# A change to a kernel

A Trainium2 kernel in raw Bass. Each change is traced through the code before it is run; then its result is given, and at the end why.

## The inputs

The reference program's inputs, by name, type and shape:

~~~text
x: float32 [8, 256, 512]
ctx_2048: float32 [8, 256, 512]
L0_attn_Wq: float32 [2048, 512]
L0_attn_bq: float32 [2048]
L0_attn_Wk: float32 [512, 512]
L0_attn_bk: float32 [512]
L0_attn_Wv: float32 [512, 512]
L0_attn_bv: float32 [512]
L0_attn_Wo: float32 [512, 2048]
L0_xattn_ssm_kernel: float32 [32, 512]
L0_xattn_D: float32 [32]
L0_ffn_gate_w: float32 [1408, 512]
L0_ffn_up_w: float32 [1408, 512]
L0_ffn_down_w: float32 [512, 1408]
L0_ffn_gate_s: float32 [1408]
L0_ffn_up_s: float32 [1408]
L0_ffn_down_s: float32 [512]
L1_attn_Wqkv: float32 [512, 1536]
L1_attn_q_ln_scale: float32 [512]
L1_attn_k_ln_scale: float32 [512]
L1_attn_out_W: float32 [512, 512]
L1_xattn_gamma: float32 []
L1_ffn_Wr: float32 [512, 8]
L1_ffn_br: float32 [8]
L1_ffn_Wd: float32 [8, 512, 16]
L1_ffn_bd: float32 [8, 16]
L1_ffn_Wu: float32 [8, 16, 512]
L1_ffn_bu: float32 [8, 512]
~~~

## The kernel

This version passes the check below. Parts that the changes do not touch are left out, as marked.

~~~python
from contextlib import ExitStack
import concourse.bass as bass
from concourse import mybir
P = 128
B, S, D = 8, 256, 512
T = S // P
KT = D // P
EPS = 1e-5
RING = 3 * 2 * D
F32 = mybir.dt.float32
F32R = mybir.dt.float32r
ALU = mybir.AluOpType
# ... lines 13 to 17 left out
        self.sems = []
        self.x0 = ctx.enter_context(nc.sbuf_tensor("x0", [P, T, D], F32))
        self.ring = ctx.enter_context(nc.sbuf_tensor("ring", [P, RING], F32))
        self.ident = ctx.enter_context(nc.sbuf_tensor("ident", [P, P], F32))
# ... lines 22 to 24 left out
        self.sems.append(self.nc.alloc_semaphore(name=name))
        return self.sems[-1]
    def clear(self):
        self.nc.clear_and_free_semaphores(self.sems)
        self.nc.all_engine_barrier()
        self.sems = []
# ... lines 31 to 37 left out
def over_batches(eng, body, tail=None):
    for b in range(B):
        body(b, b % 2, b == 0, b == B - 1)
    if tail:
        tail(B, 0)
# ... lines 43 to 47 left out
    def __init__(self, core, name, ahead, parts):
        self.pieces = [(dram, hi, lo) for dram, (hi, lo) in zip(ahead.weights, parts, strict=True)]
        self.buf, self.depth, self.loaded = ahead.buf, ahead.depth, ahead.loaded
        self.hi_done = core.sem(f"{name}_hi_done")
        self.lo_done = core.sem(f"{name}_lo_done")
    def load(self, sp, start=0, end=None):
        for n in range(max(start, self.depth), end or len(self.pieces)):
            sp.wait_ge(self.lo_done, n - self.depth + 1)
            sp.dma_start(self.buf(n), self.pieces[n][0]).then_inc(self.loaded[n % self.depth], 16)
    def round_hi(self, act, start, end):
        for n in range(start, end):
            act.wait_ge(self.loaded[n % self.depth], 16 * (n // self.depth + 1))
            act.activation(self.pieces[n][1], self.buf(n), ACT.Copy).then_inc(self.hi_done, 1)
    def take_lo(self, dve, start, end):
        for n in range(start, end):
            dve.wait_ge(self.hi_done, n + 1)
            dve.tensor_tensor(self.pieces[n][2], self.buf(n), self.pieces[n][1], ALU.subtract).then_inc(self.lo_done, 1)
class Ahead:
    def __init__(self, core, name, src, weights=(), size=RING, depth=None):
        self.core, self.src, self.weights, self.size, self.depth = core, src, weights, size, depth or RING // size
        self.x_loaded = core.nc.alloc_semaphore(name=f"{name}_x_loaded0")
        self.loaded = [core.nc.alloc_semaphore(name=f"{name}_w_loaded{i}") for i in range(self.depth if weights else 0)]
# ... lines 70 to 83 left out
        self.core, self.src = core, src
        sb = lambda n, s, dt: ctx.enter_context(nc.sbuf_tensor(f"{name}_{n}", s, dt))
        self.x = [core.x0, sb("x1", [P, T, D], F32)]
        self.hi = [sb(f"xt_hi{u}", [P, KT, S], F32R) for u in range(2)]
        self.lo = [sb(f"xt_lo{u}", [P, KT, S], F32R) for u in range(2)]
        self.bank = ctx.enter_context(nc.psum_tensor(f"{name}_xt_psum", [P, 2, S], F32))
# ... lines 90 to 93 left out
    def load(self, sp, b, u):
        sp.dma_start(self.x[u][:], rows(self.src, b)).then_inc(self.loaded[u], 16)
    def wait_loaded(self, eng, b, u):
        eng.wait_ge(self.loaded[u], 16 * (b // 2) + 16 if ints(b) else 8 * (b - u) + 16)
    def turn(self, pe, b, u, halves=(0, 1)):
# ... lines 99 to 107 left out
    def round_hi(self, act, b, u, halves=(0, 1)):
        for r in halves:
            act.wait_ge(self.turned, 2 * b + r + 1)
            act.activation(self.hi[u][:, 2 * r:2 * r + 2, :], self.bank[:], ACT.Copy).then_inc(self.hi_done, 1)
    def take_lo(self, dve, b, u, halves=(0, 1)):
        for r in halves:
            dve.wait_ge(self.hi_done, 2 * b + r + 1)
            dve.tensor_tensor(self.lo[u][:, 2 * r:2 * r + 2, :], self.bank[:],
                              self.hi[u][:, 2 * r:2 * r + 2, :], ALU.subtract).then_inc(self.lo_done, 1)
# ... lines 117 to 121 left out
        self.core, self.dst = core, dst
        sb = lambda n, s: ctx.enter_context(nc.sbuf_tensor(f"{name}_{n}", s, F32))
# ... lines 124 to 134 left out
        self.stored = core.sem(f"{name}_stored")
# ... lines 136 to 143 left out
    def power(self, pool, b):
        pool.wait_ge(self.mv_done, T * b + T)
        wait_from(pool, self.y_done, T * b)
        pool.tensor_tensor(self.rstd[:], self.mv[:, :, 1], self.core.eps[:], ALU.add).then_inc(self.eps_added, 1)
        pool.wait_ge(self.eps_added, b + 1)
        pool.tensor_tensor(self.rstd[:], self.rstd[:], self.core.minus_half[:], ALU.pow).then_inc(self.rstd_done, 1)
# ... lines 150 to 157 left out
    def store(self, sp, b, row=None, r=None):
# ... lines 159 to 177 left out
H0, KVH, HD = 16, 4, 128
# ... lines 179 to 184 left out
def l0_keys_values(core, ahead, after, kv, x, bk, bv):
    nc = core.nc
    with ExitStack() as ctx:
        sb = lambda n, s, dt=F32: ctx.enter_context(nc.sbuf_tensor(n, s, dt))
        pb = lambda n, s: ctx.enter_context(nc.psum_tensor(n, s, F32))
        W = KVH * HD
        wk = [sb(f"wk_{x}", [P, KT, W], F32R) for x in ("hi", "lo")]
        wv = [sb(f"wv_{x}", [P, KT, W], F32R) for x in ("hi", "lo")]
        split = Split(core, "wkv", ahead, [(w[0][:, k:k + 2, :], w[1][:, k:k + 2, :]) for w in (wk, wv) for k in (0, 2)])
        xt = Transposed(core, ctx, "a1", x, ahead)
# ... lines 195 to 205 left out
        with nc.Block() as block:
# ... lines 207 to 268 left out
            def _(pe):
# ... lines 270 to 290 left out
                def body(b, u, first, last):
# ... lines 292 to 297 left out
                    if first:
                        pe.wait_ge(split.lo_done, len(split.pieces))
                    for t in range(T):
                        if not last:
# ... lines 302 to 314 stand in the diff
        xt = Transposed(core, ctx, "a2", x, ahead)
        norm = Norm(core, ctx, "n1", y)
        bq_col, bq1 = sb("bq_col", [P, H0]), sb("bq1", [P, H0])
        ex = [sb(f"ex{j}", [P, 2, S]) for j in range(2)]
# ... lines 319 to 326 stand in the diff
        q_mm, eq_done, mq_done, sq_done = (core.sem(n) for n in ("q_mm", "eq_done", "mq_done", "sq_done"))
        a_mm, dn_done, rn_done, at_done = (core.sem(n) for n in ("a_mm", "dn_done", "rn_done", "at_done"))
# ... lines 329 to 333 left out
        with nc.Block() as block:
            @block.sync
            def _(sp):
# ... lines 337 to 340 left out
                def body(b, u, first, last):
                    norm.store(sp, b)
                    if not last and not (ints(b) and b >= B - 2):
                        xt.load(sp, b + 2, u)
                for b in range(B - 1):
                    body(b, b % 2, b == 0, b == B - 2)
# ... lines 347 to 359 stand in the diff
                split.round_hi(act, 0, 2)
                def scale(b, p):
# ... lines 362 to 373 left out
                def body(b, u, first, last):
                    for p, attend, _ in steps(b, first):
# ... lines 376 to 379 left out
                        act.activation(ex[p % 2][:], ex[p % 2][:], ACT.Exp).then_inc(eq_done, 1)
                        if p in (4, 6) and not last:
# ... lines 382 to 391 stand in the diff
                dve.wait_ge(bq_loaded, 16)
                dve.tensor_scalar(bq1[:], bq_col[:], 1.0, None, ALU.add).then_inc(bq1_set, 1)
# ... lines 394 to 447 left out
            def _(pe):
# ... lines 449 to 490 left out
                def body(b, u, first, last):
                    xt.wait_ready(pe, b)
                    for p, now, before in steps(b, first):
# ... lines 494 to 500 left out
                        for c, r in now:
# ... lines 502 to 512 stand in the diff
NCOL = PAIRS * B
LB = D // P
HB = HI * B
PAD = P
WIN = 12 * B
# ... lines 518 to 525 stand in the diff
    nc = core.nc
    with nc.sbuf_tensor("kpad", [HC, PAD + D], F32) as kpad, nc.sbuf_tensor("dcol", [HC, 1], F32) as dcol:
        zeroed, loaded, added, stored = (core.sem(f"kpad_{n}") for n in ("zeroed", "loaded", "added", "stored"))
# ... lines 529 to 544 left out
def pair_rows(dram, p):
    return dram.rearrange("(b s) d -> s b d", b=B)[2 * HI * p:2 * HI * (p + 1)]
class MixerAhead(Ahead):
# ... lines 548 to 583 stand in the diff
        gu_ps = [pb(f"gu_ps{k}", [P, 2, S]) for k in range(2)]
        d_ps = [pb(f"d_ps{t}", [P, D]) for t in range(T)]
        xt_ps = pb("m_xt_ps", [P, 2, S])
# ... lines 587 to 598 stand in the diff
        gu_mm, sg_done, hm_done, hh_done, hl_done, d_mm, d_scaled, added = (s(n) for n in (
# ... lines 600 to 674 stand in the diff
                store(NB - 1)
                sp.wait_ge(stored[(NB - 1) % 3], 32 * ((NB - 1) // 3 + 1))
# ... lines 677 to 691 stand in the diff
                        pool.wait_ge(y2_done, p)
                    pool.tensor_tensor(rstd2[:], mv2[:, 1:2], core.eps[:, 0:1], ALU.add).then_inc(ve2_done, 1)
                    pool.wait_ge(ve2_done, p + 1)
                    pool.tensor_tensor(rstd2[:], rstd2[:], core.minus_half[:, 0:1], ALU.pow).then_inc(rstd2_done, 1)
                def block_power(m):
                    pool.wait_ge(mv3_done, T * m + T)
                    if m:
                        pool.wait_ge(y3_done, T * m)
# ... lines 700 to 710 stand in the diff
                        block_power(m - 1)
# ... lines 712 to 725 stand in the diff
                        if h >= 3:
                            act.wait_ge(pr_done, h - 2)
# ... lines 728 to 748 stand in the diff
                        if m:
                            act.wait_ge(gu_mm, NJ * m)
                        act.activation(xh[:, 2 * r:2 * r + 2, :], xt_ps[:], ACT.Copy).then_inc(xh_done, 1)
# ... lines 752 to 757 left out
                def round_h(m, j):
# ... lines 759 to 762 left out
                    act.activation(hh[n % 2][:], hm[:], ACT.Copy).then_inc(hh_done, 1)
                def conv(t):
# ... lines 765 to 781 stand in the diff
                        if t is not None:
# ... lines 783 to 786 left out
                    if t is not None and j != 0:
                        conv(t)
# ... lines 789 to 796 stand in the diff
                    dve.wait_ge(low_done, h + 1)
                    dve.tensor_tensor(around(y, 0, WIN, 5), around(y, 0, WIN, 5), around(q, 4 * B, B, 5), ALU.mult)\
# ... lines 799 to 805 stand in the diff
                    dve.wait_ge(fold_done, 3 * h + 1)
                    dve.tensor_tensor(around(y, WIN, WIN, 2), around(y, WIN, WIN, 2), around(y, 3 * WIN, WIN, 2), ALU.add)\
                       .then_inc(fold_done, 1)
                    dve.wait_ge(fold_done, 3 * h + 2)
                    dve.tensor_tensor(at(1), at(1), at(2), ALU.add).then_inc(fold_done, 1)
                    dve.wait_ge(fold_done, 3 * h + 3)
# ... lines 812 to 824 left out
                def pair_apply(p):
                    m, t = divmod(p, T)
                    r = xb[m % 3][:, t, :]
                    dve.wait_ge(rstd2_done, p + 1)
                    dve.tensor_scalar(r, r, mv2[:, 0:1], rstd2[:], ALU.subtract, ALU.mult).then_inc(y2_done, 1)
# ... lines 830 to 860 left out
                def apply(m):
                    dve.wait_ge(rstd3_done, m + 1)
                    r = xb[m % 3]
                    for t in range(T):
                        dve.tensor_scalar(r[:, t, :], r[:, t, :], mv3[:, t, 0:1], rstd3[:, t:t + 1],
                                          ALU.subtract, ALU.mult).then_inc(y3_done, 1)
                def conv(t):
                    if t % 2 and 3 <= t <= NU + 1:
# ... lines 869 to 881 stand in the diff
                        if m:
# ... lines 883 to 897 left out
            def _(pe):
                tr_free = []
                def turn(src, sem, freed):
                    if tr_free:
                        pe.wait_ge(*tr_free.pop())
                    for k in range(LB):
                        last = pe.transpose(tr[:, k, :], src[k], core.ident[:])
# ... lines 905 to 933 stand in the diff
                    if t < NU:
                        unit(t)
# ... lines 936 to 963 left out
                def down(m, j):
                    n = NJ * m + j
                    if m == 0:
                        pe.wait_ge(split.lo_done, 3 * j + 3)
# ... lines 968 to 970 left out
                    for t in range(T):
                        ts = slice(t * P, (t + 1) * P)
# ... lines 973 to 979 stand in the diff
                        if m:
                            down(m - 1, NJ - 1)
# ... lines 982 to 994 left out
NG, GH = 4, 4
# ... lines 996 to 1003 left out
        sb = lambda n, s, dt=F32: ctx.enter_context(nc.sbuf_tensor(n, s, dt))
        pb = lambda n, s: ctx.enter_context(nc.psum_tensor(n, s, F32))
        w = [sb(f"wqkv_{x}", [P, KT, 3, D], F32R) for x in ("hi", "lo")]
        wo = [sb(f"wout_{x}", [P, KT, D], F32R) for x in ("hi", "lo")]
        split = Split(core, "wqkvo", ahead, [[part[:, k:k + 2, i, :] for part in w] for i in range(3) for k in (0, 2)]
                      + [[part[:, k:k + 2, :] for part in wo] for k in (0, 2)])
        norm = Norm(core, ctx, "n4", y)
        xb = [core.x0, sb("d_x1", [P, T, D])]
        xh = [sb(f"d_xt_hi{u}", [P, KT, S], F32R) for u in range(2)]
        xl = [sb(f"d_xt_lo{u}", [P, KT, S], F32R) for u in range(2)]
# ... lines 1014 to 1030 left out
        sums = [sb(f"sums{i}", [P, T, GH]) for i in range(2)]
# ... lines 1032 to 1046 left out
        x_loaded = [ahead.x_loaded, s("x_loaded1")]
# ... lines 1048 to 1050 left out
        rq_done, kn_done, q_turned, k_turned = s("rq_done"), s("kn_done"), s("q_turned"), s("k_turned")
        q_copied, k_copied = s("q_copied"), s("k_copied")
# ... lines 1053 to 1076 left out
                def load(b):
                    sp.dma_start(xb[b % 2][:], rows(x, b)).then_inc(x_loaded[b % 2], 16)
# ... lines 1079 to 1377 left out
                def turn_q(b, t, n=0):
                    in_spare(2 if b else t, n, q_copied, T * b + t + 1)
                    pe.wait_ge(p_free[unit_bank(b, 0, t)], unit_count(b, 0, t))
                    for g in range(NG):
                        last = pe.transpose(q_bank(b, t)[:, g, :], qn[t][:, g * P:(g + 1) * P], core.ident[:])
                    last.then_inc(q_turned, 1)
# ... lines 1384 to 1478 left out
HT = P // CX
XSCALE = CX ** -0.5
NQ = D // P
# ... lines 1482 to 1486 left out
        sb = lambda n, s, dt=F32: ctx.enter_context(nc.sbuf_tensor(n, s, dt))
        pb = lambda n, s: ctx.enter_context(nc.psum_tensor(n, s, F32))
        norm = Norm(core, ctx, "n5", y)
# ... lines 1490 to 1492 left out
        parts = {n: sb(f"e_{n}", [P, T, D], F32R) for n in ("xh", "xl", "ch", "cl")}
# ... lines 1494 to 1499 left out
        sums = [sb(f"e_sums{i}", [P, HT, NQ]) for i in range(2)]
# ... lines 1501 to 1509 left out
        x_loaded, c_loaded, g_loaded = [ahead.x_loaded, s("x1")], [ahead.loaded[0], s("c1")], s("g_loaded")
# ... lines 1511 to 1514 left out
        c_turned, m_read, s_mm, nb_done, e_done = (s(n) for n in (
            "c_turned", "m_read", "s_mm", "nb_done", "e_done"))
# ... lines 1517 to 1535 left out
        def take_lo(eng, b, u, n):
            hi, done, lo, src, mine = (("xh", xh_done, "xl", xs, xl_done) if n == "xl"
                                       else ("ch", ch_done, "cl", cs, cl_done))
            eng.wait_ge(done, b + 1)
            eng.tensor_tensor(parts[lo][:], src[u][:], parts[hi][:], ALU.subtract).then_inc(mine, 1)
# ... lines 1541 to 1544 left out
                def load(b, u):
                    sp.dma_start(xs[u][:], rows(x, b)).then_inc(x_loaded[u], 16)
                    sp.dma_start(cs[u][:], rows(ctx_in, b)).then_inc(c_loaded[u], 16)
# ... lines 1548 to 1609 left out
                def context(b, u, r):
                    act.wait_ge(c_turned, 2 * b + r + 1)
                    wait_from(act, v_mm, T * (b - 1))
                    act.activation(vt[u][:, 2 * r:2 * r + 2, :].rearrange("p k s -> p (k s)"), m_ps[:], ACT.Copy)\
                       .then_inc(m_read, 1)
# ... lines 1615 to 1792 left out
        sb = lambda n, s, dt=F32: ctx.enter_context(nc.sbuf_tensor(n, s, dt))
        pb = lambda n, s: ctx.enter_context(nc.psum_tensor(n, s, F32))
        norm = Norm(core, ctx, "n6", y)
# ... lines 1796 to 1819 left out
        x_loaded, xr_loaded = [ahead.x_loaded, s("x1")], [s("xr0"), s("xr1")]
# ... lines 1821 to 1830 left out
                def load(b, u):
                    sp.dma_start(xs[u][:], rows(x, b)).then_inc(x_loaded[u], 16)
# ... lines 1833 to 1882 left out
                def body(b, u, first, last):
                    if not last:
                        turned(b + 1, 1 - u)
                    if not first:
                        hidden(b - 1, 1 - u)
                    exponential(b)
# ... lines 1889 to 2020 left out
def decoder(nc, x, ctx, ctx_rev, wqT, bq, wkT, bk, wvT, bv, woT, ssm_kernel, d_skip, gateT, upT, downT, gate_s,
            up_s, down_s, wqkv, q_scale, k_scale, wout, gamma, wr, br, wdn, bd, wup, bu, out):
    with ExitStack() as stack:
        core = Core(nc, stack)
        between = [nc.dram_tensor(f"x_after_{i}", (B * S, D), F32, kind="Internal").ap() for i in range(1, 6)]
        padded = nc.dram_tensor("padded_kernels", (HC, PAD + D), F32, kind="Internal").ap()
        to_kv = Ahead(core, "a1", x, kv_weights(wkT, wvT), 2 * D)
        to_attention = Ahead(core, "a2", x, qo_weights(wqT, woT), 2 * D)
        to_mixer = MixerAhead(core, "b", ctx_rev, ffn_weights(gateT, upT, downT), D, 3)
        to_causal = Ahead(core, "d", between[2], qkvo_weights(wqkv, wout), 2 * D)
        to_cross = Ahead(core, "e", between[3], [rows(ctx, 0)], 2 * D)
# ... lines 2032 to 2042 stand in the diff
        l1_experts(core, to_experts, between[4], out, wr, br, wdn, bd, wup, bu)
def kernel(x, ctx_2048, L0_attn_Wq, L0_attn_bq, L0_attn_Wk, L0_attn_bk, L0_attn_Wv, L0_attn_bv, L0_attn_Wo,
# ... lines 2045 to 2056 left out
    context = tokens(ctx_2048)
# ... lines 2058 to 2073 left out
    args = [nc.dram_tensor(name, a.shape, mybir.dt.from_np(a.dtype), kind="ExternalInput").ap()
            for name, a in arrays.items()]
    args.append(nc.dram_tensor("out_x", (B * S, D), F32, kind="ExternalOutput").ap())
    decoder(nc, *args)
    return run(nc, [arrays], core_ids=[0]).results[0]["out_x"].reshape(B, S, D)
~~~

## The check

Each version is built for the chip and then run in the instruction-level simulator with its race detector on. The run must end, and the outputs must be finite and agree with the reference within bounds. A version can fail by a data race, a semaphore race, a deadlock, NaN or inf, wrong values, a read of memory that it has not written, or a refusal by the build. The simulator fills memory that was never written with NaN and refuses most reads of bytes that still belong to an earlier tile.

## Change 1, to the kernel above

~~~diff
--- before.py
+++ after.py
@@ -302,13 +302,13 @@
                             xt.turn(pe, b + 1, 1 - u, [t])
                         project(wv, v_ps, v_mm, v_done, b, u, [t])
                 over_batches(pe, body, lambda b, u: products(b - 1))
-def l0_attention(core, ahead, after, kv, x, y, bq):
+def l0_attention(core, ahead, after, kv, x, y, bq, first_heads):
     nc = core.nc
     NP = H0 // 2
     with ExitStack() as ctx:
         sb = lambda n, s, dt=F32: ctx.enter_context(nc.sbuf_tensor(n, s, dt))
         pb = lambda n, s: ctx.enter_context(nc.psum_tensor(n, s, F32))
-        wq = [sb(f"wq_{x}", [P, KT, H0 * HD], F32R) for x in ("hi", "lo")]
+        wq = first_heads.wq
         wo = [sb(f"wo_{x}", [P, H0, D], F32R) for x in ("hi", "lo")]
         split = Split(core, "wqo", ahead, [part for p in range(NP) for part in (
             [w[:, :, 2 * p * HD:(2 * p + 2) * HD] for w in wq], [w[:, 2 * p:2 * p + 2, :] for w in wo])])
@@ -319,8 +319,11 @@
         at = sb("at", [P, T, 2 * HD])
         rn = sb("rn", [P, T, 2])
         th, tl = sb("th", [P, 2, S], F32R), sb("tl", [P, 2, S], F32R)
-        q_ps = [pb(f"q_ps{j}", [P, 2, S]) for j in range(2)]
-        a_ps = [pb(f"a_ps{t}", [P, 2, 256]) for t in range(T)]
+        q_pair, a_pair = pb("q_ps", [P, 2, 2, S]), pb("a_ps", [P, T, 2, 256])
+        q_ps = [q_pair[:, j, :, :] for j in range(2)]
+        a_ps = [a_pair[:, t, :, :] for t in range(T)]
+        y_ps = [pair[:].rearrange("p j h n -> p j (h n)") for pair in (q_pair, a_pair)]
+        c_bank = xt.bank[:].rearrange("p k (t n) -> p (k t) n", t=T)
         t_ps = pb("t_ps", [P, 2, S])
         o_ps = [pb(f"o_ps{t}", [P, D]) for t in range(T)]
         bq_loaded, bq1_set = core.sem("bq_loaded"), core.sem("bq1_set")
@@ -347,13 +350,23 @@
                 sp.wait_ge(norm.stored, 16)
                 after.load_x(sp)
                 after.load_weights(sp)
+                sp.wait_ge(q_mm, NP * B)
+                first_heads.windows(sp, 0)
+                first_heads.windows(sp, 1)
+                first_heads.context(sp, 2)
                 body(B - 1, 1, False, True)
+                first_heads.windows(sp, 2)
                 sp.wait_ge(norm.stored, 16 * B)
+                first_heads.queries(sp, 0)
+                first_heads.queries(sp, 1)
+                first_heads.windows(sp, 3)
             @block.gpsimd
             def _(pool):
-                def body(b, u, first, last):
+                for b in range(B - 1):
                     norm.power(pool, b)
-                over_batches(pool, body)
+                for h in range(4):
+                    first_heads.products(pool, h)
+                norm.power(pool, B - 1)
             @block.scalar
             def _(act):
                 xt.round_hi(act, 0, 0)
@@ -382,10 +395,20 @@
                             xt.round_hi(act, b + 1, 1 - u, [p // 2 - 2])
                         for c, r in attend:
                             scale(c, r)
+                            if b == B - 1 and p == NP - 1:
+                                act.wait_ge(q_mm, NP * B)
+                                first_heads.copy_c(act, 0, c_bank)
                             round_t(c, r)
                 def tail(b, u):
                     scale(b - 1, NP - 1)
+                    for h in range(2):
+                        first_heads.squares(act, h)
                     round_t(b - 1, NP - 1)
+                    first_heads.copy_c(act, 1, c_bank)
+                    for h in range(2, 4):
+                        first_heads.squares(act, h)
+                    for t in range(4):
+                        first_heads.copy_y(act, t, y_ps[t % 2])
                 over_batches(act, body, tail)
             @block.vector
             def _(dve):
@@ -502,11 +525,19 @@
                             turn(c, r)
                         if p in (3, 5) and not last:
                             xt.turn(pe, b + 1, 1 - u, [(p - 3) // 2])
+                        if p == 5 and last:
+                            first_heads.turn_c(pe, 0, c_bank)
                 def tail(b, u):
                     attend(b - 1, NP - 1)
                     project_out(b - 1, NP - 2)
                     turn(b - 1, NP - 1)
+                    pe.wait_ge(first_heads.c_copied, 1)
+                    first_heads.turn_c(pe, 1, c_bank)
                     project_out(b - 1, NP - 1)
+                    for t in range(4):
+                        if t >= 2:
+                            pe.wait_ge(first_heads.ys_done, t - 1)
+                        first_heads.unit(pe, t, y_ps[t % 2])
                 over_batches(pe, body, tail)
 HC, HI = 32, 8
 PAIRS = HI * (HI + 1) // 2
@@ -518,8 +549,10 @@
 EXT = 3 * B
 XCOL = 4 * WIN + HB
 NU = 2 * HC
-UP = 13
+UP = 12
+UP_PIECES = 10
 SLOTS_WITH_UNIT = (0, 1, 3, 4, 5, 7, 8, 9)
+FIRST_SLOTS = (0, 1, 2, 3, 4, 5, 7, 8, 9)
 NB = HC // 4
 LAST_TICK = 4 * (HC // 2 - 1) + 8
 def pad_kernels(core, kernel, dskip, padded):
@@ -548,36 +581,143 @@
     def load_x(self, sp):
         for p in range(2):
             sp.dma_start(self.core.x0[:, p, :], pair_rows(self.src, p)).then_inc(self.x_loaded, 16)
+def around(tile, first, step, count):
+    whole = tile if len(tile.ap) == 3 else tile.rearrange("p k r n -> p k (r n)")
+    start = whole[:, :, first:first + 1]
+    return bass.AP(tensor=start.tensor, offset=start.offset,
+                   ap=[list(start.ap[0]), list(start.ap[1]), [step, count], [1, HB]])
+SHARED = 2 * 4 * KT * H0 * HD
+class Convolution:
+    def __init__(self, core, start, ahead, x, ctx_rev, padded):
+        self.core, self.ahead = core, ahead
+        self.x, self.ctx_rev, self.padded = x, ctx_rev, padded
+        place = [start]
+        def take(name, shape, dt=F32):
+            tile = core.nc.alloc_sbuf_tensor_at(name, shape, dt, offset=place[0])
+            size = 4
+            for n in shape[1:]:
+                size *= n
+            place[0] += size
+            return tile
+        self.wq = [take(f"wq_{i}", [P, KT, H0 * HD], F32R) for i in ("hi", "lo")]
+        assert place[0] == start + SHARED
+        place[0] = start
+        self.wd_lo = take("wd_lo", [P, NJ, D], F32R)
+        place[0] -= 2 * 4 * LB * XCOL
+        self.early = [take(f"ccy{k}", [P, LB, XCOL]) for k in (2, 3)]
+        self.steady = [take(f"ccy{k}", [P, LB, XCOL]) for k in range(2)]
+        self.ct = take("ct", [P, LB, 2, 2, HB])
+        self.toep = [take(f"toep{k}", [P, D]) for k in range(2)]
+        self.xb = [take(f"m_x{k}", [P, T, D]) for k in range(2)]
+        self.crow = take("c_row", [P, D])
+        self.qt = [take(f"qt{k}", [P, LB, 2, HB]) for k in range(2)]
+        self.ot = take("ot", [P, LB, P])
+        self.xh = take("m_xt_hi", [P, KT, S], F32R)
+        assert place[0] <= start + SHARED
+        self.sems = []
+        def s(n):
+            self.sems.append(core.nc.alloc_semaphore(name="m_" + n))
+            return self.sems[-1]
+        self.c_loaded, self.toep_loaded = s("c_loaded"), [s("toep_loaded0"), s("toep_loaded1")]
+        self.q_loaded = [[s(f"q_loaded{k}{t}") for t in range(T)] for k in range(3)]
+        self.c_turned, self.c_copied, self.cc_done, self.sq_done = s("c_turned"), s("c_copied"), s("cc_done"), s("sq_done")
+        self.conv_mm, self.ys_done, self.ot_done = s("conv_mm"), s("ys_done"), s("ot_done")
+        self.stored = [s(f"stored{k}") for k in range(3)]
+    def ccy(self, h):
+        return self.early[h % 2] if h in (2, 3) else self.steady[h % 2]
+    def wait_free(self, eng, h):
+        if h >= 4:
+            eng.wait_ge(self.ot_done, h - 3 if h < 6 else h - 1)
+    def windows(self, sp, h):
+        row = self.padded[h:h + 1, 1:1 + D]
+        if h >= 2:
+            sp.wait_ge(self.conv_mm, 2 * h - 2)
+        sp.dma_start(self.toep[h % 2][:], bass.AP(tensor=row.tensor, offset=row.offset, ap=[[1, P], [1, D]]))\
+          .then_inc(self.toep_loaded[h % 2], 16)
+    def queries(self, sp, p):
+        m, t = divmod(p, T)
+        if m >= 3:
+            sp.wait_ge(self.stored[m % 3], 32 * (m // 3))
+        elif m == 2:
+            sp.wait_ge(self.c_turned, 2)
+        xb = (self.xb + [self.core.x0])[m % 3]
+        sp.dma_start(xb[:, t, :], pair_rows(self.x, p)).then_inc(self.q_loaded[m % 3][t], 16)
+    def context(self, sp, p):
+        if p > 2:
+            sp.wait_ge(self.c_turned, p)
+        sp.dma_start(self.crow[:], pair_rows(self.ctx_rev, p)).then_inc(self.c_loaded, 16)
+    def products(self, pool, h):
+        p = h // 2
+        c, out = self.ct[:, :, h % 2, :, :], self.ccy(h)
+        self.wait_free(pool, h)
+        pool.wait_ge(self.c_copied, p + 1)
+        pool.tensor_tensor(out[:, :, 0:HB // 2], c[:, :, 0, 0:HB // 2], c[:, :, 0, HB // 2:HB], ALU.mult)
+        pool.tensor_tensor(out[:, :, HB // 2:HB // 2 + 3 * HB].rearrange("p k (r n) -> p k r n", r=3),
+                           around(c, 0, 0, 3), around(c, 5 * B, B, 3), ALU.mult).then_inc(self.cc_done, 1)
+    def copy_c(self, act, p, bank):
+        act.wait_ge(self.c_turned, p + 1)
+        if p:
+            act.wait_ge(self.cc_done, 2 * p)
+            act.wait_ge(self.sq_done, 2 * p)
+        act.activation(self.ct[:].rearrange("p k h r n -> p (k h) r n"),
+                       bank.rearrange("p k (h n) -> p (k h) n", h=2).unsqueeze(2).to_broadcast([P, 2 * LB, 2, HB]),
+                       ACT.Copy).then_inc(self.c_copied, 1)
+    def squares(self, act, h):
+        self.wait_free(act, h)
+        act.wait_ge(self.c_copied, h // 2 + 1)
+        act.activation(self.ccy(h)[:, :, NCOL - HB:NCOL], self.ct[:, :, h % 2, 0, :], ACT.Square).then_inc(self.sq_done, 1)
+    def copy_y(self, act, t, yp):
+        h, half = divmod(t, 2)
+        act.wait_ge(self.conv_mm, t + 1)
+        y = self.ccy(h)[:, 2 - 2 * half:4 - 2 * half, :]
+        slots = yp[:, :, HB // 2:NCOL].rearrange("p k (r n) -> p k r n", r=4)
+        act.activation(y[:, :, 0:HB].rearrange("p k (r n) -> p k r n", r=2),
+                       yp[:, :, 0:HB // 2].unsqueeze(2).to_broadcast([P, 2, 2, HB // 2]), ACT.Copy)
+        act.activation(around(y, WIN, WIN, 4), slots, ACT.Copy)
+        act.activation(around(y, WIN + HB, WIN, 3)[:, :, :, 0:EXT], slots[:, :, 0:3, 0:EXT], ACT.Copy)\
+           .then_inc(self.ys_done, 1)
+    def turn_c(self, pe, p, bank):
+        pe.wait_ge(*((self.ahead.x_loaded, 32) if p < 2 else (self.c_loaded, 16 * (p - 1))))
+        src = self.core.x0[:, p, :] if p < 2 else self.crow[:]
+        for k in range(LB):
+            last = pe.transpose(bank[:, k, :], src[:, k * P:(k + 1) * P], self.core.ident[:])
+        last.then_inc(self.c_turned, 1)
+    def unit(self, pe, t, yp):
+        h, half = divmod(t, 2)
+        if half == 0:
+            pe.wait_ge(self.cc_done, h + 1)
+            pe.wait_ge(self.sq_done, h + 1)
+            pe.wait_ge(self.toep_loaded[h % 2], 16 * (h // 2) + 16)
+        for lo in (2 - 2 * half, 3 - 2 * half):
+            for li in range(lo + 1):
+                last = pe.matmul(yp[:, lo % 2, 0:NCOL], self.toep[h % 2][:, (lo - li) * P:(lo - li + 1) * P],
+                                 self.ccy(h)[:, li, 0:NCOL], start=(li == 0), stop=(li == lo))
+        last.then_inc(self.conv_mm, 1)
 INTER = 1408
 NJ = INTER // P
 def ffn_weights(gateT, upT, downT):
     return [piece for j in range(NJ) for piece in (
         blocks_of(gateT, 0, KT, slice(j * P, (j + 1) * P)), blocks_of(upT, 0, KT, slice(j * P, (j + 1) * P)),
         blocks_of(downT, j, 1, slice(0, D)))]
-def l0_mixer(core, ahead, after, x, y, ctx_rev, padded, gs, us, ds):
+def l0_mixer(core, ahead, after, cv, x, y, gs, us, ds):
     nc = core.nc
     with ExitStack() as ctx:
         sb = lambda n, s, dt=F32: ctx.enter_context(nc.sbuf_tensor(n, s, dt))
         pb = lambda n, s: ctx.enter_context(nc.psum_tensor(n, s, F32))
         wg = [sb(f"wg_{x}", [P, KT, INTER], F32R) for x in ("hi", "lo")]
         wu = [sb(f"wu_{x}", [P, KT, INTER], F32R) for x in ("hi", "lo")]
-        wd = [sb(f"wd_{x}", [P, NJ, D], F32R) for x in ("hi", "lo")]
+        wd = [sb("wd_hi", [P, NJ, D], F32R), cv.wd_lo]
         split = Split(core, "wgud", ahead, [part for j in range(NJ) for part in (
             [w[:, :, j * P:(j + 1) * P] for w in wg], [w[:, :, j * P:(j + 1) * P] for w in wu],
             [w[:, j:j + 1, :] for w in wd])])
         gs_col, us_col, ds_row = sb("gs_col", [P, NJ]), sb("us_col", [P, NJ]), sb("ds_row", [P, D])
-        xb = [sb("m_x0", [P, T, D]), sb("m_x1", [P, T, D]), core.x0]
-        crow = sb("c_row", [P, D])
-        ct = sb("ct", [P, LB, 2, 2, HB])
-        qt = [sb("qt0", [P, LB, 2, HB]), sb("qt1", [P, LB, 2, HB]),
-              core.ring[:, 3 * D:4 * D].rearrange("p (k r n) -> p k r n", k=LB, r=2)]
-        toep = [sb(f"toep{k}", [P, D]) for k in range(2)]
-        ccy = [sb(f"ccy{k}", [P, LB, XCOL]) for k in range(2)]
+        xb = cv.xb + [core.x0]
+        qt = cv.qt + [core.ring[:, 3 * D:4 * D].rearrange("p (k r n) -> p k r n", k=LB, r=2)]
         low = core.ring[:, 4 * D:4 * D + LB * 3 * HB].rearrange("p (k r n) -> p k r n", k=LB, r=3)
-        ot = sb("ot", [P, LB, P])
+        ot, xh = cv.ot, cv.xh
         st2, mv2, rstd2 = sb("m_st2", [P, 6]), sb("m_mv2", [P, 2]), sb("m_rstd2", [P, 1])
         st3, mv3, rstd3 = sb("m_st3", [P, T, 6]), sb("m_mv3", [P, T, 2]), sb("m_rstd3", [P, T])
-        xh, xl = sb("m_xt_hi", [P, KT, S], F32R), sb("m_xt_lo", [P, KT, S], F32R)
+        xl = sb("m_xt_lo", [P, KT, S], F32R)
         sg, hm = sb("sg", [P, S]), sb("hm", [P, S])
         hh = [sb(f"hh{k}", [P, S], F32R) for k in range(2)]
         hl = [sb(f"hl{k}", [P, S], F32R) for k in range(2)]
@@ -587,12 +727,10 @@
         tr = pb("m_tr_ps", [P, LB, P])
         yp = pb("yp", [P, 2, 512])
         s = lambda n: core.sem("m_" + n)
-        c_loaded, q_loaded = s("c_loaded"), [[s(f"q_loaded{k}{t}") for t in range(T)] for k in range(3)]
-        toep_loaded, scales_loaded = [s("toep_loaded0"), s("toep_loaded1")], s("scales_loaded")
-        c_turned, q_turned, o_turned = s("c_turned"), s("q_turned"), s("o_turned")
-        c_copied, q_copied, o_added = s("c_copied"), s("q_copied"), s("o_added")
-        cc_done, sq_done, conv_mm, ys_done = s("cc_done"), s("sq_done"), s("conv_mm"), s("ys_done")
-        low_done, pr_done, fold_done, ot_done = s("low_done"), s("pr_done"), s("fold_done"), s("ot_done")
+        q_loaded, ot_done, stored = cv.q_loaded, cv.ot_done, cv.stored
+        scales_loaded = s("scales_loaded")
+        q_turned, o_turned, q_copied, o_added = s("q_turned"), s("o_turned"), s("q_copied"), s("o_added")
+        low_done, pr_done, fold_done = s("low_done"), s("pr_done"), s("fold_done")
         st2_done, mv2_done, ve2_done, rstd2_done, y2_done = (s(n) for n in (
             "st2_done", "mv2_done", "ve2_done", "rstd2_done", "y2_done"))
         x_turned, xh_done, xl_done = s("x_turned"), s("xh_done"), s("xl_done")
@@ -600,75 +738,58 @@
             "gu_mm", "sg_done", "hm_done", "hh_done", "hl_done", "d_mm", "d_scaled", "added"))
         st3_done, mv3_done, ve3_done, rstd3_done, y3_done = (s(n) for n in (
             "st3_done", "mv3_done", "ve3_done", "rstd3_done", "y3_done"))
-        stored = [s(f"stored{k}") for k in range(3)]
-        def around(tile, first, step, count):
-            whole = tile if len(tile.ap) == 3 else tile.rearrange("p k r n -> p k (r n)")
-            start = whole[:, :, first:first + 1]
-            return bass.AP(tensor=start.tensor, offset=start.offset,
-                           ap=[list(start.ap[0]), list(start.ap[1]), [step, count], [1, HB]])
         def schedule():
-            for t in range(UP):
-                yield None, None, t
             t = UP
             for m in range(NB):
                 for j in range(NJ):
-                    if j in SLOTS_WITH_UNIT and t <= LAST_TICK:
+                    if j in (FIRST_SLOTS if m == 0 else SLOTS_WITH_UNIT) and t <= LAST_TICK:
                         yield m, j, t
                         t += 1
                     else:
                         yield m, j, None
-        def pieces(m, j, t):
-            if m is None:
-                return range(t, t + 1)
-            return range(UP + 2 * j, min(UP + 2 * j + 2, len(split.pieces))) if m == 0 else range(0)
+        def pieces(m, j):
+            return range(UP_PIECES + 2 * j + (j > 6), UP_PIECES + 2 * j + 2 + (j >= 6)) if m == 0 else range(0)
         def heads_at(t):
             return (t + 1) // 2 if t % 2 and 3 <= t <= 2 * HC - 3 else None
         with nc.Block() as block:
             @block.sync
             def _(sp):
-                def windows(h):
-                    row = padded[h:h + 1, 1:1 + D]
-                    if h >= 2:
-                        sp.wait_ge(conv_mm, 2 * h - 2)
-                    sp.dma_start(toep[h % 2][:], bass.AP(tensor=row.tensor, offset=row.offset, ap=[[1, P], [1, D]]))\
-                      .then_inc(toep_loaded[h % 2], 16)
-                def queries(p):
-                    m, t = divmod(p, T)
-                    if m >= 3:
-                        sp.wait_ge(stored[m % 3], 32 * (m // 3))
-                    elif m == 2:
-                        sp.wait_ge(c_turned, 2)
-                    sp.dma_start(xb[m % 3][:, t, :], pair_rows(x, p)).then_inc(q_loaded[m % 3][t], 16)
-                def context(p):
-                    if p > 2:
-                        sp.wait_ge(c_turned, p)
-                    sp.dma_start(crow[:], pair_rows(ctx_rev, p)).then_inc(c_loaded, 16)
                 def store(m):
                     sp.wait_ge(y3_done, T * m + T)
                     for t in range(T):
                         sp.dma_start(pair_rows(y, T * m + t), xb[m % 3][:, t, :]).then_inc(stored[m % 3], 16)
-                windows(0)
-                windows(1)
-                for p in range(3):
-                    queries(p)
-                context(2)
+                def piece(n):
+                    if n + split.depth < len(split.pieces):
+                        split.load(sp, n + split.depth, n + split.depth + 1)
+                cv.queries(sp, 2)
+                cv.queries(sp, 3)
                 sp.dma_start(gs_col[:], gs).then_inc(scales_loaded, 16)
                 sp.dma_start(us_col[:], us).then_inc(scales_loaded, 16)
                 sp.dma_start(ds_row[:], ds.partition_broadcast(P)).then_inc(scales_loaded, 16)
+                piece(0)
+                cv.windows(sp, 4)
+                piece(1)
+                cv.context(sp, 3)
+                piece(2)
+                cv.windows(sp, 5)
+                piece(3)
+                piece(4)
+                cv.windows(sp, 6)
+                piece(5)
+                cv.context(sp, 4)
+                for n in range(6, UP_PIECES):
+                    piece(n)
                 for m, j, t in schedule():
-                    if t is not None and t % 2 == 0 and 2 <= t // 2 + 1 < HC:
-                        windows(t // 2 + 1)
-                    if t is not None and t % 4 == 2 and 3 <= (t + 6) // 4 < HC // 2:
-                        context((t + 6) // 4)
+                    if t is not None and t % 2 == 0 and t // 2 + 1 < HC:
+                        cv.windows(sp, t // 2 + 1)
+                    if t is not None and t % 4 == 2 and (t + 6) // 4 < HC // 2:
+                        cv.context(sp, (t + 6) // 4)
                     if m is not None and j == 2 and m >= 1:
                         store(m - 1)
-                    if t is not None and t % 4 == 2 and 3 <= (t + 2) // 4 + 1 < HC // 2 and (t + 2) // 4 + 1 < 4:
-                        queries((t + 2) // 4 + 1)
-                    if t is not None and t % 4 == 3 and 4 <= (t + 1) // 4 < HC // 2:
-                        queries((t + 1) // 4)
-                    for n in pieces(m, j, t):
-                        if n + split.depth < len(split.pieces):
-                            split.load(sp, n + split.depth, n + split.depth + 1)
+                    if t is not None and t % 4 == 3 and (t + 1) // 4 < HC // 2:
+                        cv.queries(sp, (t + 1) // 4)
+                    for n in pieces(m, j):
+                        piece(n)
                 for k in range(2):
                     sp.wait_ge(stored[(NB - 2 - k) % 3], 32 * ((NB - 2 - k) // 3 + 1))
                 after.load_weights(sp)
@@ -677,15 +798,6 @@
                 after.load_x(sp)
             @block.gpsimd
             def _(pool):
-                def products(h):
-                    p = h // 2
-                    c, out = ct[:, :, h % 2, :, :], ccy[h % 2]
-                    if h >= 2:
-                        pool.wait_ge(ot_done, h - 1)
-                    pool.wait_ge(c_copied, p + 1)
-                    pool.tensor_tensor(out[:, :, 0:HB // 2], c[:, :, 0, 0:HB // 2], c[:, :, 0, HB // 2:HB], ALU.mult)
-                    pool.tensor_tensor(out[:, :, HB // 2:HB // 2 + 3 * HB].rearrange("p k (r n) -> p k r n", r=3),
-                                       around(c, 0, 0, 3), around(c, 5 * B, B, 3), ALU.mult).then_inc(cc_done, 1)
                 def pair_power(p):
                     pool.wait_ge(mv2_done, p + 1)
                     if p:
@@ -700,11 +812,14 @@
                     pool.tensor_tensor(rstd3[:], mv3[:, :, 1], core.eps[:], ALU.add).then_inc(ve3_done, 1)
                     pool.wait_ge(ve3_done, m + 1)
                     pool.tensor_tensor(rstd3[:], rstd3[:], core.minus_half[:], ALU.pow).then_inc(rstd3_done, 1)
-                products(0)
-                products(1)
+                cv.products(pool, 4)
+                cv.products(pool, 5)
+                pair_power(0)
+                pair_power(1)
+                cv.products(pool, 6)
                 for m, j, t in schedule():
                     if t is not None and heads_at(t):
-                        products(heads_at(t))
+                        cv.products(pool, heads_at(t))
                     if t is not None and t % 4 == 3 and t >= 7:
                         pair_power((t - 7) // 4)
                     if m is not None and j == 1 and m >= 1:
@@ -712,14 +827,6 @@
                 block_power(NB - 1)
             @block.scalar
             def _(act):
-                def copy_c(p):
-                    act.wait_ge(c_turned, p + 1)
-                    if p:
-                        act.wait_ge(cc_done, 2 * p)
-                        act.wait_ge(sq_done, 2 * p)
-                    act.activation(ct[:].rearrange("p k h r n -> p (k h) r n"),
-                                   tr[:].rearrange("p k (h n) -> p (k h) n", h=2).unsqueeze(2).to_broadcast([P, 2 * LB, 2, HB]),
-                                   ACT.Copy).then_inc(c_copied, 1)
                 def copy_q(p):
                     act.wait_ge(q_turned, p + 1)
                     for h in (2 * p, 2 * p + 1):
@@ -728,21 +835,6 @@
                         half = tr[:, :, h % 2 * HB:h % 2 * HB + HB]
                         act.activation(qt[h % 3][:], half.unsqueeze(2).to_broadcast([P, LB, 2, HB]), ACT.Copy)\
                            .then_inc(q_copied, 1)
-                def squares(h):
-                    if h >= 2:
-                        act.wait_ge(ot_done, h - 1)
-                    act.wait_ge(c_copied, h // 2 + 1)
-                    act.activation(ccy[h % 2][:, :, NCOL - HB:NCOL], ct[:, :, h % 2, 0, :], ACT.Square).then_inc(sq_done, 1)
-                def copy_y(t):
-                    h, half = divmod(t, 2)
-                    act.wait_ge(conv_mm, t + 1)
-                    y = ccy[h % 2][:, 2 - 2 * half:4 - 2 * half, :]
-                    slots = yp[:, :, HB // 2:NCOL].rearrange("p k (r n) -> p k r n", r=4)
-                    act.activation(y[:, :, 0:HB].rearrange("p k (r n) -> p k r n", r=2),
-                                   yp[:, :, 0:HB // 2].unsqueeze(2).to_broadcast([P, 2, 2, HB // 2]), ACT.Copy)
-                    act.activation(around(y, WIN, WIN, 4), slots, ACT.Copy)
-                    act.activation(around(y, WIN + HB, WIN, 3)[:, :, :, 0:EXT], slots[:, :, 0:3, 0:EXT], ACT.Copy)\
-                       .then_inc(ys_done, 1)
                 def round_x(m):
                     for r in range(2):
                         act.wait_ge(x_turned, 2 * m + r + 1)
@@ -765,17 +857,39 @@
                     if t % 4 == 0 and t // 4 < HC // 2:
                         copy_q(t // 4)
                     if t < NU:
-                        copy_y(t)
+                        cv.copy_y(act, t, yp[:])
                     if heads_at(t):
-                        squares(heads_at(t))
+                        cv.squares(act, heads_at(t))
                     if t % 4 == 1 and (t + 3) // 4 < HC // 2:
-                        copy_c((t + 3) // 4)
-                copy_c(0)
-                squares(0)
-                squares(1)
+                        cv.copy_c(act, (t + 3) // 4, tr[:])
+                copy_q(0)
+                split.round_hi(act, 0, 1)
+                cv.copy_y(act, 4, yp[:])
+                copy_q(1)
+                split.round_hi(act, 1, 2)
+                cv.copy_y(act, 5, yp[:])
+                cv.copy_c(act, 2, tr[:])
+                split.round_hi(act, 2, 3)
+                cv.squares(act, 4)
+                cv.copy_y(act, 6, yp[:])
+                split.round_hi(act, 3, 4)
+                cv.squares(act, 5)
+                cv.copy_y(act, 7, yp[:])
+                split.round_hi(act, 4, 6)
+                cv.copy_y(act, 8, yp[:])
+                copy_q(2)
+                split.round_hi(act, 6, 7)
+                cv.copy_y(act, 9, yp[:])
+                cv.copy_c(act, 3, tr[:])
+                split.round_hi(act, 7, 8)
+                cv.copy_y(act, 10, yp[:])
+                split.round_hi(act, 8, 9)
+                cv.copy_y(act, 11, yp[:])
+                cv.squares(act, 6)
+                split.round_hi(act, 9, 10)
                 act.wait_ge(scales_loaded, 48)
                 for m, j, t in schedule():
-                    for n in pieces(m, j, t):
+                    for n in pieces(m, j):
                         split.round_hi(act, n, n + 1)
                     if m is not None and j == 0:
                         round_x(m)
@@ -789,8 +903,8 @@
             @block.vector
             def _(dve):
                 def terms(h):
-                    y, q = ccy[h % 2][:], qt[h % 3][:]
-                    dve.wait_ge(ys_done, 2 * h + 2)
+                    y, q = cv.ccy(h)[:], qt[h % 3][:]
+                    dve.wait_ge(cv.ys_done, 2 * h + 2)
                     dve.wait_ge(q_copied, h + 1)
                     dve.tensor_tensor(low, around(y, WIN + 3 * B, WIN - B, 3), around(q, 3 * B, -B, 3), ALU.mult)\
                        .then_inc(low_done, 1)
@@ -799,7 +913,7 @@
                        .then_inc(pr_done, 1)
                 def sums(h):
                     p, base = h // 2, h % 2 * HB
-                    y = ccy[h % 2][:]
+                    y = cv.ccy(h)[:]
                     at = lambda k: y[:, :, k * WIN:k * WIN + HB]
                     dve.wait_ge(pr_done, h + 1)
                     dve.tensor_tensor(around(y, WIN, WIN, 3), around(y, WIN, WIN, 3), low, ALU.add).then_inc(fold_done, 1)
@@ -869,13 +983,34 @@
                         sums((t - 3) // 2)
                     if t % 4 == 3 and t >= 7:
                         pair_statistics((t - 7) // 4)
-                    if t % 4 == 0 and t >= 8:
+                    if t % 4 == 0 and t > UP:
                         pair_apply((t - 8) // 4)
                     if t % 2 == 0 and 2 <= t <= NU:
                         terms(t // 2 - 1)
+                terms(0)
+                sums(0)
+                split.take_lo(dve, 0, 1)
+                terms(1)
+                sums(1)
+                split.take_lo(dve, 1, 2)
+                terms(2)
+                sums(2)
+                pair_statistics(0)
+                split.take_lo(dve, 2, 3)
+                terms(3)
+                sums(3)
+                pair_apply(0)
+                split.take_lo(dve, 3, 5)
+                pair_statistics(1)
+                split.take_lo(dve, 5, 7)
+                pair_apply(1)
+                terms(4)
+                split.take_lo(dve, 7, 8)
+                sums(4)
+                split.take_lo(dve, 8, 10)
                 dve.wait_ge(scales_loaded, 48)
                 for m, j, t in schedule():
-                    for n in pieces(m, j, t):
+                    for n in pieces(m, j):
                         split.take_lo(dve, n, n + 1)
                     if m is not None and j == 0:
                         lo_x(m, 0)
@@ -905,29 +1040,19 @@
                     last.then_inc(sem, 1)
                     tr_free.append(freed)
                 def turn_c(p):
-                    pe.wait_ge(*((ahead.x_loaded, 32) if p < 2 else (c_loaded, 16 * (p - 1))))
-                    src = core.x0[:, p, :] if p < 2 else crow[:]
-                    turn([src[:, k * P:(k + 1) * P] for k in range(LB)], c_turned, (c_copied, p + 1))
+                    pe.wait_ge(*tr_free.pop())
+                    cv.turn_c(pe, p, tr[:])
+                    tr_free.append((cv.c_copied, p + 1))
                 def turn_q(p):
                     m, t = divmod(p, T)
                     pe.wait_ge(q_loaded[m % 3][t], 16 * (m // 3 + 1))
-                    turn([xb[m % 3][:, t, k * P:(k + 1) * P] for k in range(LB)], q_turned, (q_copied, p + 1))
+                    turn([xb[m % 3][:, t, k * P:(k + 1) * P] for k in range(LB)], q_turned, (q_copied, 2 * p + 2))
                 def turn_o(p):
                     pe.wait_ge(ot_done, 2 * p + 2)
                     turn([ot[:, k, :] for k in range(LB)], o_turned, (o_added, p + 1))
                 def unit(t):
-                    h, half = divmod(t, 2)
-                    if half == 0:
-                        pe.wait_ge(cc_done, h + 1)
-                        pe.wait_ge(sq_done, h + 1)
-                        pe.wait_ge(toep_loaded[h % 2], 16 * (h // 2) + 16)
-                    if t:
-                        pe.wait_ge(ys_done, t)
-                    for lo in (2 - 2 * half, 3 - 2 * half):
-                        for li in range(lo + 1):
-                            last = pe.matmul(yp[:, lo % 2, 0:NCOL], toep[h % 2][:, (lo - li) * P:(lo - li + 1) * P],
-                                             ccy[h % 2][:, li, 0:NCOL], start=(li == 0), stop=(li == lo))
-                    last.then_inc(conv_mm, 1)
+                    pe.wait_ge(cv.ys_done, t)
+                    cv.unit(pe, t, yp[:])
                 def conv(t):
                     if t % 4 == 0 and t // 4 < HC // 2:
                         turn_q(t // 4)
@@ -973,7 +1098,21 @@
                         last = three_pass(pe, d_ps[t][:], hh[n % 2][:, ts], hl[n % 2][:, ts], wd[0][:, j, :], wd[1][:, j, :],
                                           j == 0, j == NJ - 1)
                     last.then_inc(d_mm, 1)
-                turn_c(0)
+                turn_q(0)
+                unit(4)
+                turn_q(1)
+                unit(5)
+                turn_c(2)
+                unit(6)
+                unit(7)
+                turn_o(0)
+                unit(8)
+                turn_q(2)
+                unit(9)
+                turn_c(3)
+                unit(10)
+                turn_o(1)
+                unit(11)
                 for m, j, t in schedule():
                     if m is not None and j == 0:
                         turn_x(m, 0)
@@ -2032,11 +2171,15 @@
         to_experts = Ahead(core, "f", between[4])
         constants(core, to_kv)
         pad_kernels(core, ssm_kernel, d_skip, padded)
-        with nc.sbuf_tensor("kv", [P, B, KVH, HD + 1], F32) as kv:
-            l0_keys_values(core, to_kv, to_attention, kv, x, bk, bv)
-            l0_attention(core, to_attention, to_mixer, kv, x, between[0], bq)
-        core.clear()
-        l0_mixer(core, to_mixer, to_causal, between[0], between[2], ctx_rev, padded, gate_s, up_s, down_s)
+        start = -(-nc.sbuf_base // 32) * 32
+        with nc.sbuf_tensor("shared", [P, SHARED // 4], F32):
+            cv = Convolution(core, start, to_mixer, between[0], ctx_rev, padded)
+            with nc.sbuf_tensor("kv", [P, B, KVH, HD + 1], F32) as kv:
+                l0_keys_values(core, to_kv, to_attention, kv, x, bk, bv)
+                l0_attention(core, to_attention, to_mixer, kv, x, between[0], bq, cv)
+            core.clear()
+            core.sems += cv.sems
+            l0_mixer(core, to_mixer, to_causal, cv, between[0], between[2], gate_s, up_s, down_s)
         core.clear()
         l1_attention(core, to_causal, to_cross, between[2], between[3], q_scale, k_scale)
         l1_cross(core, to_cross, to_experts, between[3], ctx, between[4], gamma)
~~~

### Trace

1. The diff in order.
 - l0_attention: `wq` becomes `first_heads.wq`; q_ps and a_ps become views of q_pair and a_pair; y_ps and c_bank are new views.
 - SP: waits `q_mm >= NP*B`, then windows, context and queries around the last store. Pool: products 0..3 before `norm.power(B-1)`. ACT: copy_c, squares and copy_y. PE: turn_c 0 and 1, units 0..3.
 - Constants: UP 13 to 12, UP_PIECES 10, FIRST_SLOTS.
 - Convolution: overlaid SBUF tiles, its own semaphores, and the moved helper functions.
 - l0_mixer: uses cv tiles, a hand-ordered prologue on each engine, a new pieces().
 - decoder: the "shared" tensor, and cv.sems added to core.sems after the clear.

2. Addresses. wq takes 2 x 4*2048*4 = 65536 bytes = SHARED, so the first assert holds. wd_lo is 11*512*4 = 22528. XCOL = 448, so one ccy is 7168; stepping back 14336 puts early at 8192..22528 and steady at 22528..36864. Then ct ends at 40960, toep 45056, xb 53248, crow 55296, qt 59392, ot 61440, xh 65536. The second assert holds exactly. Mixer space does not grow: the moved tiles summed to the same 65536 before.

3. Does wd_lo overwrite live early tiles? Block j of wd_lo is at 2048*j, so ccy2 (8192) meets j=4, piece 14, and ccy3 (15360) meets j=7. Prologue pieces are 0..9; of wd_lo only j=0..2 are written there. Piece 14 is at slot j=2 on DVE, after `sums(3)` and also after `pair_statistics(1)`, which waits for `turn_o(1)`, itself behind `ot_done` 4. DVE waited `ys_done >= 2h+2`, and copy_y waited conv_mm, which waited cc_done and sq_done, so the other engines are ordered too. Closed.

4. Does any cv write land while wq is still read? SP waits `q_mm` 64 before windows(0) and context(2); `copy_c(act, 0, ...)` waits the same; products and squares wait c_copied. Only matmuls read wq last. Closed, with q_mm's increment itself in left-out lines; one per pair fits 64.

5. c_bank is xt.bank, one 2 KiB bank. turn_c(0) is at p == 5 of batch 7, after `xt.wait_ready(pe, b)`, whose body is left out; batch 7's halves must be rounded by then for the projection to be right. turn_c(1) waits c_copied 1. x_loaded 32 needs SP past store(6), whose y_done(6) comes from left-out DVE lines in batch 7; batch 6's last project_out comes in early steps of batch 7, so nothing printed forms a cycle.

6. y_ps: q_pair is two banks, a_pair two; each unit writes 288 columns in one bank per lo%2. PSUM: 1+2+2+1+2 = 8 banks. Unit 0 follows attend(7,7), which needs the finished elementwise values of q; unit 1 follows turn(7,7), which needs the scaled a. The waits are inside unseen functions, but the data dependence is complete. Unit t>=2 waits ys_done t-1. Closed.

7. Attention-tail order. Pool products 2 and 3 need c_copied 2, from copy_c(1), needing c_turned 2, cc_done 2, sq_done 2; ACT has run squares 0, 1 and pool products 0, 1. Then power(7), store(7), windows(2) with conv_mm 2 from units 0, 1, then unit 2 (toep_loaded[0] >= 32). Neither products nor project_out waits on store(7). windows(3) needs conv_mm 4, and unit 3 uses toep1, already loaded. No cycle. queries(0), (1) read between[0] after stored 16*B.

8. Columns read by unit: products write 0..224, squares 224..288; all 288 are written. c_copied covers ct. wait_free: h=4 wants ot_done 1, h=5 2, h=6 5; prior users are heads 0, 1, 4. Correct.

9. Semaphores over the clear: cv.sems are not in core.sems at the first clear, so counts survive (ys_done 4, conv_mm 4, c_turned 2). `core.sems += cv.sems` follows. Good.

10. Mixer prologue. PE unit(4) waits ys_done 4 and toep_loaded[0] 32: both met. turn_q(0) finds tr_free empty; the chain of frees is q_copied 2, q_copied 4, c_copied 3, o_added 1, q_copied 6, c_copied 4, o_added 2, each popped once. copy_q adds two per pair, so `2 * p + 2` is the right count.
 ACT: copy_q(1) h=3 waits pr_done 1, from terms(0); squares(4) waits ot_done 1; copy_q(2) waits pr_done 3, from terms(2); squares(6) waits ot_done 5, from sums(4).
 DVE: sums(2) would overwrite ot; its guard is in left-out lines, and whatever wait on o_turned it holds is met by turn_o(0), which follows unit(7) and needs only sums 0, 1. sums(4) likewise follows turn_o(1), behind unit(10).

11. Could the weight ring stall it? load n waits lo_done n-2. Piece 5 needs lo_done 3, after pair_statistics(0). ACT's round of pieces 4, 5 precedes copy_y(8); PE has reached turn_o(0) by then, so it is met. Piece 6 needs lo_done 4, after pair_apply(0), whose power follows products(5). Piece 7 needs 5; its rounding precedes copy_y(10). Piece 8 needs 6, after pair_statistics(1), from turn_o(1), which needs unit(10), copy_y(9) and windows(5): earlier in every queue. Piece 9 needs 7. SP's windows(6) wants conv_mm 10; unit(9) waits copy_y(8). All advance.

12. schedule from t=12: windows 7, context 5 (t=14), queries 4 (t=15), copy_q 3, squares 7, copy_c 4, terms 5, sums 5; each continues the prologue. pair_apply at t=16 gives 2, since `t > UP` skips 12. m=0 covers t=12..20 in nine slots, so pair_apply(3) at 20 precedes m=1. 9+56 slots cover 57 ticks. pieces: j=5 20,21; j=6 22..24; j=7 25,26; j=10 31,32: all 33 once, ahead of down's 3j+3.

13. queries(4) into x0 waits c_turned 2; crow refills wait c_turned p. Ring use: pieces 0..3D, qt[2] at 3D, low at 4D..4D+768, inside 3072.

14. Weighing: the riskiest new access is the cv writes over wq, closed by `wait_ge(q_mm, NP*B)` on SP and ACT. The remaining doubt is the left-out DVE ordering behind turn_c(0). The forecast is that it passes.

Verdict before the run: it passes the check (chance of passing: 82 in 100).

### Result

The version passed the check. It also gave the right result on a Trainium2 chip.

## Why change 1 passed

A near version failed with a data race:

~~~text
PsumBankConflict: PSUM bank conflict (core 0): PE WRITE(m_tr_ps) and the earlier Activation READ(m_tr_ps) both use PSUM bank 5, partitions 0-31, and nothing orders them: the earlier instruction is Activation instruction #488 and engine PE is only synchronized with Activation instructions through #487.
Prior Instruction I-6957 : ACT Activation out=[dt.float32@qt1_123_set:[[512, 128], [1, 512]]] in=[dt.float32@m_tr_ps_set+64:[[512, 128], [128, 4], [0, 2], [1, 64]], 0, 1, 0] func=ActivationFunctionType.Copy  update:S[m_q_copied]++1
[cut]
~~~

From that version to this one:

~~~diff
--- before.py
+++ after.py
@@ -989,22 +989,21 @@
                         terms(t // 2 - 1)
                 terms(0)
+                sums(0)
                 split.take_lo(dve, 0, 1)
                 terms(1)
-                sums(0)
+                sums(1)
                 split.take_lo(dve, 1, 2)
-                sums(1)
                 terms(2)
+                sums(2)
+                pair_statistics(0)
                 split.take_lo(dve, 2, 3)
                 terms(3)
-                pair_statistics(0)
-                sums(2)
-                split.take_lo(dve, 3, 4)
                 sums(3)
                 pair_apply(0)
-                split.take_lo(dve, 4, 6)
+                split.take_lo(dve, 3, 5)
                 pair_statistics(1)
-                split.take_lo(dve, 6, 7)
+                split.take_lo(dve, 5, 7)
+                pair_apply(1)
                 terms(4)
-                pair_apply(1)
                 split.take_lo(dve, 7, 8)
                 sums(4)
@@ -1048,5 +1047,5 @@
                     m, t = divmod(p, T)
                     pe.wait_ge(q_loaded[m % 3][t], 16 * (m // 3 + 1))
-                    turn([xb[m % 3][:, t, k * P:(k + 1) * P] for k in range(LB)], q_turned, (q_copied, p + 1))
+                    turn([xb[m % 3][:, t, k * P:(k + 1) * P] for k in range(LB)], q_turned, (q_copied, 2 * p + 2))
                 def turn_o(p):
                     pe.wait_ge(ot_done, 2 * p + 2)
~~~

The place that could most easily break is the hand-ordered mixer prologue, where PE runs `turn_q(0)`, `unit(4)`, `turn_q(1)`, and both turns write the one bank `tr`. `copy_q(p)` reads that bank twice, once per head, and each read does `.then_inc(q_copied, 1)`, so pair p is finished only at `2 * p + 2`. The line `turn(..., q_turned, (q_copied, 2 * p + 2))` makes the next turn wait for both reads.

The near version had `(q_copied, p + 1)`. For p = 0 that is 1, which the first copy satisfies. `unit(4)` adds `ys_done` 4, already reached in the attention block, and no wait on `q_copied`. The message fits: an Activation read at `m_tr_ps_set+64` (the odd head's half) into `qt1` is #488, while PE is synchronized only through #487. Likely the pair is head 1's copy against the transposes of `turn_q(1)`; the PE instruction is not printed.

The kernel before the change also had `p + 1`. Likely it was protected because ACT runs `copy_q` ahead of `copy_y`, and a later `unit` waits `ys_done` before `tr` is turned again; part of that PE order is left out.

The rule comes from the message and from the Trainium skill's PSUM page: two engines on one bank and quadrant must be ordered by semaphore.

The trace in hindsight. The forecast was right. Step 10 decided it: it counted two `q_copied` increments per pair, accepted `2 * p + 2` and listed the frees 2, 4, 3, 1, 6, 4, 2, which recount correctly. One detail is false: step 7 has unit 2 wait for `toep_loaded[0] >= 32` from windows(2), but `divmod(2, 2)` gives head 1, so unit 2 reads toep1 and waits `toep_loaded[1] >= 16`; it is unit 4 that needs `toep_loaded[0]` at 32. Unit 2 therefore depends on less than the step says, and its conclusion of no cycle stands. Step 14 ranked the `wq` overlay as riskiest, but the near version broke at the count of step 10, whose PSUM consequence was not spelled out. Steps 4, 5, 6 and 10 rested partly on left-out lines: the `q_mm` increment, `wait_ready`, the waits inside attend and turn, and the guard in `sums`. The result settles those doubts for this version, as well as the space of the keys-and-values block under the 65536-byte shared tensor, which no step summed.

To carry over. When a change puts two uses of one PSUM bank closer together on an engine, recount how many increments the earlier reader makes and check that the wait asks for the last one, because a wait elsewhere may have been covering a count that was too low.
